# A change to a kernel

A Trainium2 kernel in raw Bass. Each change is traced through the code before it is run; then its result is given, and at the end why.

## The inputs

From the reference program:

~~~python
kernel_name = 'mk_macaron_d1_jaxref_r8_4bf8b1'
~~~

The reference program's inputs, by name, type and shape:

~~~text
L0_attn_x: float32 [4, 512, 256]
L0_attn_Wq: float32 [256, 256]
L0_attn_bq: float32 [256]
L0_attn_Wk: float32 [256, 256]
L0_attn_bk: float32 [256]
L0_attn_Wv: float32 [256, 256]
L0_attn_bv: float32 [256]
L0_attn_Wo: float32 [256, 256]
L0_attn_bo: float32 [256]
L0_ffn_Wg: float32 [8, 256, 256]
L0_ffn_Wu: float32 [8, 256, 256]
L0_ffn_Wd: float32 [8, 256, 256]
L0_ffn_Wr: float32 [256, 8]
L0_ffn_temperature: float32 [1]
~~~

## The kernel

This version passes the check below. Parts that the changes do not touch are left out, as marked.

~~~python
import concourse.bass as bass
from concourse import mybir
from contextlib import ExitStack
F32 = mybir.dt.float32
F32R = mybir.dt.float32r
BF16 = mybir.dt.bfloat16
I32 = mybir.dt.int32
ALU = mybir.AluOpType
ACT = mybir.ActivationFunctionType
AX = mybir.AxisListType
P = 128
BATCH, T, D = 4, 512, 256
E, F = 8, 256
H = 16
HD = D // H
KT = D // P
FT = F // P
NT = BATCH * T // P
QT = T // P
EPS = 1e-5
GOLD = 0.36787944117144233
LOWER = 0.21231792754821915
UPPER = 0.5
MASKED = -1.0e30
RSQRT_SEED = float(0x5F3759DF)
CB = E * FT
NBLOCK = 2 * BATCH
NCH = NBLOCK * CB
LAG = 2
EARLY = 8
WARM = 16
NG, NA = 2, 4
NHID, NHT = 3, 2
NWB, NWD, NSTAGE, NST = 2, 2, 3, 3
GH = 4
GR = H // GH
HT = T // 2
HM = P // HD
Q_PARTS = (0, 0, 0, 1, 1, 2)
K_PARTS = (0, 1, 2, 0, 1, 0)
KROWS = len(Q_PARTS) * HD
SROWS = KROWS + 2
LAYOUT = [[(0, 0, 0)], [(1, 0, 0)], [(0, 1, 0), (0, 3, 384)], [(1, 1, 0), (1, 3, 384)],
          [(0, 2, 0), (1, 2, 256)]]
WHERE = {(h, j): (k, c) for k, row in enumerate(LAYOUT) for h, j, c in row}
PB = len(LAYOUT)
GB = 2 * PB
MASKS = 3
CONSTS = 7
ROUTE_PIECES = 8
NEWTON = 3
STATS_OF = [(0, 1), (1, BATCH)] + 2 * [(b, b + 1) for b in range(BATCH)]
def f32(ap):
    return ap.bitcast(F32)
class Chain:
    def __init__(self, eng, sem):
        self.eng, self.sem, self.count = eng, sem, 0
    def __call__(self, ins):
        self.count += 1
        ins.then_inc(self.sem, 1)
        self.eng.wait_ge(self.sem, self.count)
M0, PERIOD = 27.1, 4.55
BY_POOL = {"sg": (1, 2), "sd": (0, 1)}
def schedule():
    at = []
    def put(t, *items):
        at.extend((t, it) for it in items)
    down, high = {}, {}
# ... lines 69 to 84 left out
        sg = (-9.46, -8.8, 0.4, 3.3, 5.2, 7.6, 9.3, 11.0)[e]
        sd = (0.55, 0.9)[e] if e < NWD else down[FT * (e - NWD) + FT - 1] + 0.42
# ... lines 87 to 146 left out
        head = meet[0] - (9.8 if b else 7.65)
# ... lines 148 to 176 left out
            put(meet[GR] + 2.4 + 0.2 * p, ("t2", b, p))
            put(meet[GR] + 3.0 + 0.5 * p, ("wo", b, p))
    assert len({it for _, it in at}) == len(at)
    return spaced({it: t for t, it in at})
def spaced(t):
    follower = {"qk": "ql", "mt": "mx"}
    moved = True
    while moved:
        moved = False
        uses = sorted((it for it in t if it[0] in RING), key=lambda it: t[it])
        for before, it in zip(uses, uses[NA:]):
            left = t[before] + DELAY[LAST[before[0]]][before[0]] + 0.01
            if t[it] < left:
                if it[0] in follower:
                    t[(follower[it[0]],) + it[1:]] += left - t[it]
                t[it] = left
                moved = True
                break
    return [(x, it) for it, x in t.items()]
DELAY = {
    "act": {"wbp": 0.1, "t": 0.19, "hi": 0.34, "xt": 0.12, "x": 0.12, "route": -0.25, "wt": 0.08, "qk": 0.14, "ql": 0.16, "v": 0.45,
            "max": 0.0, "mt": 0.08, "exp": 0.06, "pv": 0.48, "t2": 0.12},
    "dve": {"small": 0.3, "bias": 0.2, "t": 0.32, "h": 0.19, "add": 0.07, "xt": 0.25, "x": 0.25, "z": 0.38, "qk": 0.26, "ql": 0.26, "max": 0.05,
            "mt": 0.2, "t1": 0.12, "t2": 0.24, "wo": 0.4},
    "pool": {"exp": 0.2},
    "sp": {"wt": 0.2, "ql": 0.4, "add": 0.3},
}
def order_of(at, engine):
    late = DELAY.get(engine, {})
    return [it for _, it in sorted(((t + late.get(it[0], 0.0), it) for t, it in at), key=lambda x: x[0])]
LAST = {k: "act" for k in ("wbp", "wt", "v", "exp", "pv")} | {
    k: "dve" for k in ("bias", "xt", "x", "z", "qk", "max", "mt", "t1", "t2", "wo")}
RING = ("bias", "xt", "z", "wbp", "wt", "x", "qk", "v", "max", "mt", "exp", "pv", "t1", "t2", "wo")
def build(nc, A, out):
    with ExitStack() as ctx:
        def sb(name, shape, dt=F32):
            return ctx.enter_context(nc.sbuf_tensor(name, shape, dt))
        def sem(name):
            return ctx.enter_context(nc.semaphore(name))
        def bank(name):
            return ctx.enter_context(nc.psum_tensor(name, [P, 512], F32))
        def dram(name, shape, dt):
            return nc.dram_tensor(name, shape, dt, kind="Internal").ap()
        at = schedule()
        PE_ORDER, ACT_ORDER, DVE_ORDER, POOL_ORDER, SP_ORDER = (
            order_of(at, e) for e in ("pe", "act", "dve", "pool", "sp"))
        USE = {it: k for k, it in enumerate(it for it in PE_ORDER if it[0] in RING)}
        ends = [it[1] for it in POOL_ORDER if it[0] == "newton" and it[2] == 1 and it[1] > 0]
        STATS_DONE = {("ln", q): ends.index(1 if q < BATCH else q - BATCH + 2) + 1 for q in range(1, NBLOCK)}
        STATS_DONE |= {("aln", b): ends.index(BATCH + 2 + b) + 1 for b in range(BATCH)}
        VAR_DONE = {it[1]: k + 1 for k, it in enumerate(it for it in DVE_ORDER if it[0] == "var")}
        XN_BEFORE, latest = {}, {}
        for it in ACT_ORDER:
            if it[0] in ("ln", "aln"):
                if it[2] in latest:
                    XN_BEFORE[it] = latest[it[2]]
                latest[it[2]] = ("xt" if it[0] == "ln" else "x",) + it[1:]
        x_res = sb("x_res", [P, NT, D])
        wgu_hi = sb("wgu_hi", [P, E, KT, 2 * F], F32R)
        wgu_lo = sb("wgu_lo", [P, E, KT, 2 * F], F32R)
# ... lines 237 to 245 left out
        ident = sb("ident", [P, P])
        rev = sb("rev", [P, QT, E])
        mask = sb("mask", [P, T], BF16)
        stats = sb("stats", [P, NT, 6])
        mv = sb("mv", [P, NT, 2])
        var = sb("var", [P, NT])
# ... lines 252 to 254 left out
        xn = [sb(f"xn{i}", [P, 2, D]) for i in range(2)]
# ... lines 256 to 260 left out
        wb = [sb(f"wb{i}", [P, T]) for i in range(NWB)]
        wt = sb("wt", [QT * E, P])
# ... lines 263 to 279 left out
        junk = sb("junk", [P, NA, T], BF16)
        mx = [sb(f"mx{i}", [P, GH * QT]) for i in range(2)]
# ... lines 282 to 291 left out
        rest = sb("rest", [P, HT])
        def over(name, shape, dt, at):
            return nc.alloc_sbuf_tensor_at(name, shape, dt, offset=at)
        ct_hi = [over(f"ct_hi{i}", [P, KT, HT], F32R, x2_at + 2048 * i) for i in range(2)]
# ... lines 296 to 300 left out
        bv_hi = over("bv_hi", [P, KT, P], F32R, cn_at)
        bv_lo = over("bv_lo", [P, KT, P], F32R, cn_at + 1024)
        minus = over("minus", [96, 2 * NST * GH * T // 96], BF16, x2_at)
        gu = [bank(f"gu{i}") for i in range(NG)]
        dn = [bank(f"dn{i}") for i in range(2)]
        ra = [bank(f"ra{i}") for i in range(NA)]
        wts_dram = dram("wts_rows", (NBLOCK, E, QT, P), F32)
        wd_dram = dram("wd_parts", (E, P, FT * 2 * D), F32)
        qk_dram = dram("qk_parts", (BATCH, 2 * KT, 3, P, T), BF16)
# ... lines 310 to 334 left out
        newton = sem("newton")
        xb_done = sem("xb_done")
        wd_st = [sem(f"wd_st{i}") for i in range(NWD)]
        wd_ld = [sem(f"wd_ld{i}") for i in range(NWD)]
        wb_ld = [sem(f"wb_ld{i}") for i in range(NWB)]
        gu_full = sem("gu_full")
        gu_free = sem("gu_free")
        tanh_done = sem("tanh_done")
        hw_done = sem("hw_done")
        hi_done = sem("hi_done")
        lo_done = sem("lo_done")
        down_done = sem("down_done")
        half_done = sem("half_done")
        x_done = sem("x_done")
        ra_full = sem("ra_full")
        ra_free = [sem(f"ra_free{i}") for i in range(NA)]
        st_done = sem("st_done")
        ln_done = sem("ln_done")
        xhi_done = sem("xhi_done")
# ... lines 354 to 372 left out
        def full(it):
            return USE[it] + 1
        def rbank(it):
            return ra[USE[it] % NA]
        def emptied(it):
            return ra_free[USE[it] % NA], USE[it] // NA + 1
        def hidden(n):
            return first_hid[n] if n < NHID else hid[n % NHID]
        def gate_low(e):
            mine = BY_POOL["sg"]
            return (pool_g_lo, mine.index(e) + 1) if e in mine else (g_lo, e + 1 - sum(k < e for k in mine))
        def down_low(e):
            mine = BY_POOL["sd"]
            return (pool_d_lo, mine.index(e) + 1) if e in mine else (d_lo, e + 1 - sum(k < e for k in mine))
        def loads_of(n, ring, first):
            return sum(1 for k in range(first, n + 1) if k % ring == n % ring)
        with nc.Block() as block:
            @block.tensor
            def _(pe):
                mm = nc.tensor.matmul
                def transpose(o, in_):
                    return nc.tensor.transpose(o, in_, ident[:, :])
                pe.wait_ge(consts, 2)
                for it in PE_ORDER:
                    kind = it[0]
                    if kind in RING:
                        o = rbank(it)
                        if USE[it] >= NA:
                            pe.wait_ge(ra_free[USE[it] % NA], USE[it] // NA)
                    if kind in ("g", "u"):
                        n, c = it[1:]
                        q, e, f, s = n // CB, n % CB // FT, n % FT, kind == "u"
                        k = 2 * n + s
                        if c == 0:
                            if n % CB == 0 and not s:
                                pe.wait_ge(*emptied(("xt", q, 0)))
                                pe.wait_ge(*emptied(("xt", q, 1)))
                            if q == 0 and f == 0 and not s:
                                pe.wait_ge(*gate_low(e))
                            if k >= NG:
                                pe.wait_ge(gu_free, k - NG + 1)
                        b_, col = gu[k % NG][:, :], s * F + f * P
                        w_hi, w_lo = wgu_hi[:, e, c, col:col + P], wgu_lo[:, e, c, col:col + P]
                        mm(b_, w_hi, xt_hi[q % 2][:, c, :], start=c == 0, stop=False)
                        mm(b_, w_lo, xt_hi[q % 2][:, c, :], start=False, stop=False)
                        last = mm(b_, w_hi, xt_lo[q % 2][:, c, :], start=False, stop=c == KT - 1)
                        if c == KT - 1:
                            last.then_inc(gu_full, 1)
                    if kind == "d":
                        n, i = it[1:]
# ... lines 423 to 457 left out
                    if kind == "z":
                        q = it[1]
                        pe.wait_ge(r_lo, 1)
                        for i in range(QT):
                            if i % 2 == 0:
                                pe.wait_ge(*emptied(("xt", q, i // 2)))
                            b_, tok = o[:, i * 2 * E:(i + 1) * 2 * E], slice(i * P, (i + 1) * P)
                            for c in range(KT):
                                mm(b_, xt_hi[q % 2][:, c, tok], wr[:, c, :], start=c == 0, stop=False)
                                last = mm(b_, xt_lo[q % 2][:, c, tok], wr[:, c, :], start=False, stop=c == KT - 1)
                        last.then_inc(ra_full, 1)
                    if kind == "warm":
                        pe.wait_ge(x_in[0], 16)
                        for _ in range(WARM):
                            mm(gu[0][:, 0:P], ident[:, :], ident[:, :], start=True, stop=True)
                    if kind == "wbp":
                        pe.wait_ge(wts_done, 1)
                        for i in range(QT):
                            last = mm(o[:, i * P:(i + 1) * P], wts[:, it[1], i:i + 1].to_broadcast([P, P]), ident[:, :],
                                      start=True, stop=True)
                        last.then_inc(ra_full, 1)
                    if kind == "wt":
                        pe.wait_ge(wts_done, it[1] + 1)
# ... lines 481 to 523 left out
                    if kind == "mt":
                        G = it[1] * GR + it[2]
# ... lines 526 to 539 left out
                    if kind == "pv":
                        b, g = it[1:]
                        G = b * GR + g
# ... lines 543 to 565 left out
            def _(act):
# ... lines 567 to 572 left out
                def normalise(dst, t):
                    return nc.scalar.activation(dst, x_res[:, t, :], ACT.Identity, scale=rstd[:, t:t + 1],
                                                bias=shift[:, t:t + 1])
                for it in ACT_ORDER:
                    kind = it[0]
                    if kind in RING:
                        o, freed = rbank(it), ra_free[USE[it] % NA]
                    if kind in ("xt", "wbp", "wt", "x", "qk", "v", "mt", "exp", "pv", "t2"):
                        act.wait_ge(ra_full, full(it))
                    if kind == "small":
# ... lines 583 to 587 left out
                                          minus[48 * c:48 * (c + 1), :]).then_inc(minus_in, 16)
                    if kind == "bias":
                        act.wait_ge(small_in, 64)
                        for c in range(KT):
                            ins = nc.scalar.activation(bv_hi[:, c, :], ident[:, :], ACT.Identity, scale=0.0, bias=bv[:, c:c + 1])
                        ins.then_inc(bv_done, 1)
                    if kind == "sg":
                        e = it[1]
                        act.wait_ge(stage_in[e % NSTAGE], 48 * (e // NSTAGE + 1))
                        nc.scalar.activation(wgu_hi[:, e, :, :], stage[e % NSTAGE][:, :, 0:2 * F],
                                             ACT.Copy).then_inc(g_hi, 1)
# ... lines 599 to 639 left out
                    if kind == "wt":
# ... lines 641 to 644 left out
                        if q == 0:
                            act.wait_ge(*emptied(it))
                            act.dma_start(wts_dram[q].rearrange("e i t -> (e i) t"), wt[:, :]).then_inc(w_st, 16)
                    if kind == "wbp":
                        nc.scalar.activation(wb[it[1]][:, :], o[:, :], ACT.Copy).then_inc(freed, 1)
                    if kind == "t":
                        n = it[1]
                        act.wait_ge(gu_full, 2 * n + 1)
                        if n >= 2 * NHID:
                            act.wait_ge(lo_done, n - NHID + 1)
                        nc.scalar.activation(hidden(n)[:, :], gu[2 * n % NG][:, :], ACT.Tanh,
                                             scale=0.5).then_inc(tanh_done, 1)
                    if kind == "hi":
                        n = it[1]
                        if n >= NHT:
                            act.wait_ge(down_done, n - NHT + 1)
                        if n < NCH - 1:
                            act.wait_ge(hw_done, n + 1)
                            nc.scalar.activation(ht_hi[n % NHT][:, :], hidden(n)[:, :], ACT.Copy).then_inc(hi_done, 1)
                        else:
                            for m in range(2):
# ... lines 666 to 694 left out
                    if kind == "mt":
                        G = it[1] * GR + it[2]
# ... lines 697 to 699 left out
                    if kind == "mx":
                        G = it[1] * GR + it[2]
# ... lines 702 to 726 left out
            def _(dve):
                link = Chain(dve, own)
                a3 = (slice(None),) * 3
                def wide(ap):
                    return ap.unsqueeze(2).to_broadcast([P, QT, E])
                def best(vals):
                    link(nc.vector.tensor_reduce(out=top[:, :], in_=vals, axis=AX.X, op=ALU.max))
                    link(nc.vector.tensor_tensor(eq[a3], vals, wide(top[:, :]), ALU.is_equal))
                    link(nc.vector.tensor_tensor(eq[a3], eq[a3], rev[a3], ALU.mult))
                    link(nc.vector.tensor_reduce(out=top[:, :], in_=eq[a3], axis=AX.X, op=ALU.max))
                def route_piece(q, k):
# ... lines 738 to 767 left out
                    if k == 7:
                        link(nc.vector.tensor_scalar(sums[:, 3, :], sums[:, 3, :], 1e-8, None, ALU.max))
                        link(nc.vector.reciprocal(sums[:, 3, :], sums[:, 3, :]))
                        if q > 0:
                            dve.wait_ge(ra_full, full(("wt", q - 1)))
                        nc.vector.scalar_tensor_tensor(out=wts[:, :, :].rearrange("p e i -> p i e"), in0=zone[a3],
                                                       scalar=0.25, in1=wide(sums[:, 3, :]), op0=ALU.mult,
                                                       op1=ALU.mult).then_inc(wts_done, 1)
                for it in DVE_ORDER:
                    kind = it[0]
                    if kind in RING:
                        o, freed = rbank(it), ra_free[USE[it] % NA]
                    if kind == "small":
                        dve.wait_ge(r_hi, 1)
                        nc.vector.tensor_tensor(wr[:, :, E:2 * E], stage_r[:, :, :], f32(wr[:, :, 0:E]),
                                                ALU.subtract).then_inc(r_lo, 1)
                        dve.wait_ge(consts, 3)
                        link(nc.vector.reciprocal(half_rt[:, :], temp[:, :]))
                        nc.vector.tensor_scalar(half_rt[:, :], half_rt[:, :], 0.5, None, ALU.mult).then_inc(rt_done, 1)
                    if kind == "bias":
                        dve.wait_ge(bv_done, 1)
# ... lines 789 to 860 left out
                    if kind == "z":
                        dve.wait_ge(ra_full, full(it))
                        nc.vector.tensor_reduce(out=z[a3], in_=o[:, 0:QT * 2 * E].rearrange("p (i s e) -> p i e s", i=QT, s=2),
                                                axis=AX.X, op=ALU.add).then_inc(freed, 1)
                    if kind == "route":
                        route_piece(*it[1:])
                    if kind == "t":
                        n = it[1]
                        tb = hidden(n)[:, :]
                        dve.wait_ge(tanh_done, n + 1)
                        nc.vector.scalar_tensor_tensor(out=tb, in0=tb, scalar=1.0, in1=gu[2 * n % NG][:, :], op0=ALU.add,
                                                       op1=ALU.mult).then_inc(gu_free, 1)
                    if kind == "h":
                        n = it[1]
                        tb, up = hidden(n), gu[(2 * n + 1) % NG]
                        dve.wait_ge(gu_free, 2 * n + 1)
                        if n < NCH - 1:
                            dve.wait_ge(gu_full, 2 * n + 2)
                            nc.vector.tensor_tensor(tb[:, :], tb[:, :], up[:, :], ALU.mult).then_inc(gu_free, 1)
                        else:
                            m = n // FT
                            dve.wait_ge(wb_ld[m % NWB], 16 * (m // NWB))
                            nc.vector.tensor_tensor(tb[:, :], tb[:, :], wb[m % NWB][:, :], ALU.mult).then_inc(last_h, 1)
                            dve.wait_ge(last_h, 1)
                            dve.wait_ge(gu_full, 2 * n + 2)
                            halves = [slice(m * HT, (m + 1) * HT) for m in range(2)]
                            for half in halves:
                                nc.vector.tensor_tensor(tb[:, half], tb[:, half], up[:, half], ALU.mult).then_inc(last_h, 1)
                            for k, half in enumerate(halves):
                                dve.wait_ge(last_hi, k + 1)
# ... lines 891 to 920 left out
                    if kind == "max":
                        b, g, s = it[1:]
                        w = (s % QT + 1) * P
                        if b + g + s == 0:
                            dve.wait_ge(consts, 5)
                        dve.wait_ge(ra_full, full(it))
                        nc.vector.tensor_tensor_reduce(out=junk[:, USE[it] % NA, 0:w], in0=o[:, 0:w], in1=mask[:, T - w:T], scale=1.0,
                                                       scalar=-3.0e38, op0=ALU.add, op1=ALU.max,
                                                       accum_out=mx[(b * GR + g) % 2][:, s:s + 1]).then_inc(freed, 1)
                    if kind == "mt":
                        dve.wait_ge(mh_done, it[1] * GR + it[2] + 1)
                        nc.vector.tensor_tensor(mp[:, 1, :], o[0:GH * QT, 0:P], mp[:, 0, :], ALU.subtract).then_inc(freed, 1)
                    if kind == "t1":
                        b, g = it[1:]
# ... lines 935 to 953 left out
            def _(pool):
# ... lines 955 to 966 left out
                def keep_causal(view, n):
                    nc.gpsimd.affine_select(out=view, in_=view, compare_op=ALU.is_ge, fill=0.0, base=0,
                                            pattern=[[0, n], [1, P]], channel_multiplier=-1).then_inc(mk_done, 1)
                link = Chain(pool, newton)
                for it in POOL_ORDER:
# ... lines 972 to 997 left out
                    if kind == "sd" and it[1] in BY_POOL["sd"]:
                        e = it[1]
                        pool.wait_ge(d_hi, e + 1)
                        nc.gpsimd.tensor_tensor(wd[e % NWD][:, :, D:2 * D], stage[e % NSTAGE][:, :, 2 * F:2 * F + D],
                                                f32(wd[e % NWD][:, :, 0:D]), ALU.subtract).then_inc(pool_d_lo, 1)
                    if kind == "hi" and it[1] < NCH - 1:
                        n = it[1]
                        m = n // FT
                        tb = hidden(n)[:, :]
                        pool.wait_ge(gu_free, 2 * n + 2)
                        if m < NWB:
                            pool.wait_ge(*emptied(("wbp", m)))
                        else:
                            pool.wait_ge(wb_ld[m % NWB], 16 * (m // NWB))
                        nc.gpsimd.tensor_tensor(tb, tb, wb[m % NWB][:, :], ALU.mult).then_inc(hw_done, 1)
                    if kind == "lo" and it[1] < NCH - 1:
                        n = it[1]
                        pool.wait_ge(hi_done, n + 1)
                        nc.gpsimd.tensor_tensor(ht_lo[n % NHT][:, :], hidden(n)[:, :], f32(ht_hi[n % NHT][:, :]),
                                                ALU.subtract).then_inc(lo_done, 1)
                    if kind == "exp" and it[3] % PB == PB - 1:
                        pr = it[3] // PB
# ... lines 1020 to 1100 left out
def kernel(**inputs):
# ... lines 1102 to 1104 left out
    def raw(name):
        return np.asarray(inputs["L0_" + name])
    def row(name):
        return np.ascontiguousarray(np.broadcast_to(raw(name)[None, :], (P, raw(name).shape[0])))
# ... lines 1109 to 1125 left out
    A = {n: nc.dram_tensor("in_" + n, a.shape, mybir.dt.from_np(a.dtype), kind="ExternalInput").ap()
         for n, a in arrays.items()}
    out = nc.dram_tensor("out_x", (BATCH * T, D), F32, kind="ExternalOutput").ap()
# ... lines 1129 to 1132 left out
~~~

## The check

Each version is built for the chip and then run in the instruction-level simulator with its race detector on. The run must end, and the outputs must be finite and agree with the reference within bounds. A version can fail by a data race, a semaphore race, a deadlock, NaN or inf, wrong values, a read of memory that it has not written, or a refusal by the build. The simulator fills memory that was never written with NaN and refuses most reads of bytes that still belong to an earlier tile.

## Change 1, to the kernel above

~~~diff
--- before.py
+++ after.py
@@ -29,7 +29,7 @@
 LAG = 2
 EARLY = 8
 WARM = 16
-NG, NA = 2, 4
+NBANK, NA, NG = 6, 4, 3
 NHID, NHT = 3, 2
 NWB, NWD, NSTAGE, NST = 2, 2, 3, 3
 GH = 4
@@ -60,7 +60,7 @@
         ins.then_inc(self.sem, 1)
         self.eng.wait_ge(self.sem, self.count)
 M0, PERIOD = 27.1, 4.55
-BY_POOL = {"sg": (1, 2), "sd": (0, 1)}
+BY_POOL = {"sg": (1, 2), "sd": ()}
 def schedule():
     at = []
     def put(t, *items):
@@ -177,36 +177,283 @@
             put(meet[GR] + 2.4 + 0.2 * p, ("t2", b, p))
             put(meet[GR] + 3.0 + 0.5 * p, ("wo", b, p))
     assert len({it for _, it in at}) == len(at)
-    return spaced({it: t for t, it in at})
-def spaced(t):
-    follower = {"qk": "ql", "mt": "mx"}
-    moved = True
-    while moved:
-        moved = False
-        uses = sorted((it for it in t if it[0] in RING), key=lambda it: t[it])
-        for before, it in zip(uses, uses[NA:]):
-            left = t[before] + DELAY[LAST[before[0]]][before[0]] + 0.01
-            if t[it] < left:
-                if it[0] in follower:
-                    t[(follower[it[0]],) + it[1:]] += left - t[it]
-                t[it] = left
-                moved = True
-                break
-    return [(x, it) for it, x in t.items()]
-DELAY = {
-    "act": {"wbp": 0.1, "t": 0.19, "hi": 0.34, "xt": 0.12, "x": 0.12, "route": -0.25, "wt": 0.08, "qk": 0.14, "ql": 0.16, "v": 0.45,
-            "max": 0.0, "mt": 0.08, "exp": 0.06, "pv": 0.48, "t2": 0.12},
-    "dve": {"small": 0.3, "bias": 0.2, "t": 0.32, "h": 0.19, "add": 0.07, "xt": 0.25, "x": 0.25, "z": 0.38, "qk": 0.26, "ql": 0.26, "max": 0.05,
-            "mt": 0.2, "t1": 0.12, "t2": 0.24, "wo": 0.4},
-    "pool": {"exp": 0.2},
-    "sp": {"wt": 0.2, "ql": 0.4, "add": 0.3},
-}
-def order_of(at, engine):
-    late = DELAY.get(engine, {})
-    return [it for _, it in sorted(((t + late.get(it[0], 0.0), it) for t, it in at), key=lambda x: x[0])]
-LAST = {k: "act" for k in ("wbp", "wt", "v", "exp", "pv")} | {
+    return {it: t for t, it in at}
+RING = ("bias", "xt", "z", "wbp", "wt", "x", "qk", "v", "max", "mt", "exp", "pv", "t1", "t2", "wo")
+FREED_BY = {k: "act" for k in ("wbp", "wt", "v", "exp", "pv")} | {
     k: "dve" for k in ("bias", "xt", "x", "z", "qk", "max", "mt", "t1", "t2", "wo")}
-RING = ("bias", "xt", "z", "wbp", "wt", "x", "qk", "v", "max", "mt", "exp", "pv", "t1", "t2", "wo")
+FIRST = {"dve": {"t": -1.0, "h": -1.0, "max": 0.0, "sg": 0.0, "sd": 0.0, "stats": -0.2, "route": -0.5},
+         "act": {"t": -1.0, "hi": -0.8, "exp": 0.0, "sg": 0.0, "sd": 0.0},
+         "pool": {"exp": -0.3, "newton": -0.6, "xb": 0.0},
+         "pe": {}, "sp": {}}
+BEFORE = {"dve": -0.6, "act": -0.5, "pool": -0.5, "pe": 0.0, "sp": 0.0}
+AFTER_END = {"pe": 0.25, "act": 0.15, "dve": 0.12, "pool": 0.12, "sp": 0.0}
+FREE_ORDER = ("stats", "var", "newton", "ln", "aln", "wb")
+class Plan:
+    def __init__(self, target):
+        self.target, self.ops, self.next = target, {}, {}
+    def add(self, eng, item, length, *needs, port=False, takes=None, frees=None, holds=None, lets=None, kb=0, more=0.0, then=()):
+        key = (eng,) + item
+        self.ops[key] = dict(eng=eng, item=item, length=length, needs=[n for n in needs if n], port=port, takes=takes, frees=frees,
+                             holds=holds, lets=lets, kb=kb, more=more, then=list(then),
+                             rank=self.target[item] + FIRST[eng].get(item[0], BEFORE[eng]))
+    def run(self, start):
+        last = {}
+        for key in sorted(self.ops, key=lambda k: (k[0], k[1], k[2:])):
+            o = self.ops[key]
+            if o["item"][0] in FREE_ORDER:
+                continue
+            kind = (key[0], key[1])
+            o["follows"] = last.get(kind)
+            last[kind] = key
+        waits, ready, after = {}, {}, {}
+        for key, o in self.ops.items():
+            pre = o["needs"] + o["then"] + ([o["follows"]] if o.get("follows") else [])
+            for n in pre:
+                assert n in self.ops, (key, n)
+                after.setdefault(n, []).append((key, n in o["needs"]))
+            waits[key], ready[key] = len(pre), 0.0
+        open_ = {e: [k for k in self.ops if k[0] == e and waits[k] == 0] for e in start}
+        free = dict(start)
+        busy_port = {"dve": 0.0, "pool": 0.0}
+        bank_free, bank_turn, in_use = [0.0] * NBANK, [0] * NBANK, {"g": 0, "r": 0}
+        held = {}
+        pipe = 0.0
+        BANK, TURN = {}, {}
+        order = {e: [] for e in start}
+        def earliest(key):
+            o = self.ops[key]
+            e = o["eng"]
+            t = max(free[e], ready[key])
+            if o["port"]:
+                t = max(t, busy_port["pool" if e == "dve" else "dve"])
+            if o["takes"]:
+                side = "g" if o["takes"][0] in "gu" else "r"
+                if in_use[side] >= (NG if side == "g" else NA):
+                    return None
+                spare = [x for x in bank_free if x is not None]
+                if not spare:
+                    return None
+                t = max(t, min(spare))
+            if o["holds"] is not None:
+                if held.get(o["holds"], 0.0) is None:
+                    return None
+                t = max(t, held.get(o["holds"], 0.0))
+            return t
+        left = len(self.ops)
+        while left:
+            best = None
+            for e in start:
+                times = [(earliest(k), k) for k in open_[e]]
+                times = [x for x in times if x[0] is not None]
+                if not times:
+                    continue
+                t0 = min(times)[0]
+                t, key = min((x for x in times if x[0] <= t0 + 0.1), key=lambda x: (self.ops[x[1]]["rank"], x[1]))
+                if best is None or t < best[0]:
+                    best = (t, key)
+            assert best, [(e, open_[e][:4]) for e in start]
+            t, key = best
+            o = self.ops[key]
+            e = o["eng"]
+            open_[e].remove(key)
+            order[e].append(o["item"])
+            left -= 1
+            end = free[e] = t + o["length"]
+            if o["port"]:
+                busy_port[e] = end
+            done = end + AFTER_END[e]
+            if o["kb"]:
+                pipe = max(end + 1.8, pipe) + o["kb"] / 230.0
+                done = pipe
+            done += o["more"]
+            if o["takes"]:
+                side = "g" if o["takes"][0] in "gu" else "r"
+                b = min((x, i) for i, x in enumerate(bank_free) if x is not None)[1]
+                bank_free[b] = None
+                in_use[side] += 1
+                BANK[o["takes"]], TURN[o["takes"]] = b, bank_turn[b]
+                bank_turn[b] += 1
+            if o["frees"]:
+                side = "g" if o["frees"][0] in "gu" else "r"
+                bank_free[BANK[o["frees"]]] = done
+                in_use[side] -= 1
+            if o["holds"] is not None:
+                held[o["holds"]] = None
+            if o["lets"] is not None:
+                held[o["lets"]] = done
+            self.ops[key]["at"] = t
+            for k, timed in after.get(key, ()):
+                waits[k] -= 1
+                if timed:
+                    ready[k] = max(ready[k], done)
+                if waits[k] == 0:
+                    open_[k[0]].append(k)
+        return order, BANK, TURN
+def plan():
+    target = schedule()
+    p = Plan(target)
+    def add(eng, item, *a, **k):
+        if eng == FREED_BY.get(item[0]):
+            k["frees"] = item
+        if eng == "pe" and item[0] in RING:
+            k["takes"] = item
+        p.add(eng, item, *a, **k)
+    last_of = {q: ("pe", "u", CB * (q + 1) - 1, 1) for q in range(NBLOCK)}
+    for b in range(BATCH):
+        add("sp", ("ldx", b), 0.45, kb=512)
+    for e in range(E):
+        low = [("pool" if e in BY_POOL[w] else "dve", w, e) for w in ("sg", "sd")]
+        old = [("pool" if e - NSTAGE in BY_POOL[w] else "dve", w, e - NSTAGE) for w in ("sg", "sd")] if e >= NSTAGE else []
+        add("sp", ("ld", e), 1.5, *old, kb=768)
+        add("act", ("sg", e), 1.0, ("sp", "ld", e))
+        add(low[0][0], ("sg", e), 2.4 if low[0][0] == "pool" else 1.15, ("act", "sg", e), port=True)
+        add("act", ("sd", e), 0.53, ("sp", "ld", e), ("pe", "d", FT * (e - NWD) + FT - 1, QT - 1) if e >= NWD else None,
+            ("sp", "wds", e - NWD) if e >= NWD else None)
+        add(low[1][0], ("sd", e), 1.25 if low[1][0] == "pool" else 0.6, ("act", "sd", e), port=True)
+        add("sp", ("wds", e), 0.45, low[1], kb=512)
+    for k in range(2):
+        old = [("pool" if E + k - NSTAGE in BY_POOL[w] else "dve", w, E + k - NSTAGE) for w in ("sg", "sd")]
+        add("sp", ("la", k), 1.0, *old, kb=512)
+        add("act", ("sa", k), 1.06, ("sp", "la", k))
+        add("dve", ("sa", k), 1.2, ("act", "sa", k), port=True)
+    add("act", ("small",), 1.4)
+    add("dve", ("small",), 0.5, ("act", "small"))
+    add("pe", ("warm",), 0.42 * WARM, ("sp", "ldx", 0))
+    add("act", ("bias",), 0.7, ("pool", "lo", NHID - 1))
+    add("dve", ("bias",), 1.0, ("act", "bias"), ("pe", "bias"))
+    add("pe", ("bias",), 0.71, ("act", "bias"), ("dve", "sa", 1), more=0.8)
+    for n in range(NCH):
+        q, m = n // CB, n // FT
+        head = [("dve", "xt", q, 0), ("dve", "xt", q, 1)] if n % CB == 0 else []
+        low = [("pool" if m in BY_POOL["sg"] else "dve", "sg", m)] if q == 0 and n % FT == 0 else []
+        add("pe", ("g", n, 0), 0.70, *head, *low, takes=("g", n), then=[("pe", "u", n - 1, 1)] if n else [])
+        add("pe", ("g", n, 1), 0.70)
+        add("pe", ("u", n, 0), 0.70, takes=("u", n), then=[("pe", "g", n, 1)])
+        add("pe", ("u", n, 1), 0.70)
+        add("act", ("t", n), 0.5, ("pe", "g", n, 1), ("pool", "lo", n - NHID) if n >= 2 * NHID else None)
+        add("dve", ("t", n), 0.6, ("act", "t", n), frees=("g", n))
+        add("dve", ("h", n), 0.6, ("dve", "t", n), ("pe", "u", n, 1), frees=("u", n))
+        add("pool", ("hi", n), 1.25, ("dve", "h", n), ("sp", "wb", m) if m >= NWB else ("act", "wbp", m), port=True)
+        add("act", ("hi", n), 0.53, ("pool", "hi", n), ("pe", "d", n - NHT, QT - 1) if n >= NHT else None)
+        add("pool", ("lo", n), 1.25, ("act", "hi", n), port=True)
+        if n % FT or q == 0 and m < 0:
+            ready = []
+        elif q == 0:
+            ready = [("pool" if m in BY_POOL["sd"] else "dve", "sd", m)]
+        else:
+            ready = [("sp", "wdl", m)]
+        if n % CB == 0 and q > 0:
+            ready.append(("dve", "add", q - 1))
+        for i in range(QT):
+            add("pe", ("d", n, i), 0.355, *([("pool", "lo", n)] + ready if i == 0 else []))
+    for q in range(NBLOCK):
+        add("dve", ("add", q), 1.25, ("pe", "d", CB * (q + 1) - 1, QT - 1))
+        if q >= BATCH:
+            add("sp", ("add", q), 0.9, ("dve", "add", q))
+    for m in range(NWB, NBLOCK * E):
+        store = ("act", "wt", 0) if m < E else ("sp", "wt", m // E)
+        add("sp", ("wb", m), 0.4, store, ("pool", "hi", FT * (m - NWB) + FT - 1), kb=256)
+    for m in range(E, NBLOCK * E):
+        add("sp", ("wdl", m), 0.4, ("sp", "wds", m % E), ("pe", "d", FT * (m - NWD) + FT - 1, QT - 1), kb=512)
+    for k in range(len(STATS_OF)):
+        batches = range(*STATS_OF[k])
+        pieces = [("stats", k, j) for j in range(2 * len(batches))]
+        for j, it in enumerate(pieces):
+            b = batches[j // 2]
+            if k < 2:
+                needs = [("sp", "ldx", b)]
+            elif k < BATCH + 2:
+                needs = [("dve", "wo", b, 0), ("dve", "wo", b, 1)]
+            else:
+                needs = [("dve", "add", b)]
+            add("dve", it, 0.8, *needs, ("dve",) + pieces[j - 1] if j else None)
+        add("dve", ("var", k), 0.4 + 0.3 * len(batches), ("dve",) + pieces[-1])
+        eng = "pool" if k else "dve"
+        add(eng, ("newton", k, 0), 2.3 if k else 1.2, ("dve", "var", k), port=True)
+        add(eng, ("newton", k, 1), 1.7 if k else 0.8, (eng, "newton", k, 0), port=True)
+    for q in range(NBLOCK):
+        k = min(q, 1) if q < BATCH else q - BATCH + 2
+        for m in range(2):
+            mine = "dve" if (q, m) == (0, 1) else "act"
+            add(mine, ("ln", q, m), 0.75 if mine == "dve" else 1.0, ("pool" if k else "dve", "newton", k, 1),
+                (("act" if m else "dve"), "ln", q - 1, m) if q > 1 and m == 0 and False else None, holds=("xn", m))
+            add("pe", ("xt", q, m), 0.45, (mine, "ln", q, m), last_of[q - 2] if q > 1 else None, lets=("xn", m))
+            add("act", ("xt", q, m), 0.5, ("pe", "xt", q, m))
+            add("dve", ("xt", q, m), 0.6, ("act", "xt", q, m))
+        add("pe", ("z", q), 1.8, ("dve", "xt", q, 0), ("dve", "xt", q, 1), ("dve", "small"))
+        add("dve", ("z", q), 0.22, ("pe", "z", q), ("act", "route", q - 1, 0) if q else None)
+        add("act", ("route", q, 0), 0.25, ("dve", "z", q))
+        length = (0.8, 0.9, 0.45, 0.9, 0.75, 0.5, 0.55, 0.65)
+        for k in range(ROUTE_PIECES):
+            needs = [("act", "route", q, 0)] if k == 0 else [("dve", "route", q, k - 1)]
+            if k == 0 and q:
+                needs.append(("dve", "route", q - 1, ROUTE_PIECES - 1))
+            if k == 4:
+                needs.append(("act", "route", q, 1))
+            if k == 7 and q:
+                needs.append(("pe", "wt", q - 1))
+            add("dve", ("route", q, k), length[k], *needs, port=True)
+        add("act", ("route", q, 1), 0.35, ("dve", "route", q, 0))
+        add("pe", ("wt", q), 0.12, ("dve", "route", q, ROUTE_PIECES - 1))
+        add("act", ("wt", q), 0.7 if q == 0 else 0.2, ("pe", "wt", q), ("sp" if q > 1 else "act", "wt", q - 1) if q else None,
+            kb=16 if q == 0 else 0)
+        if q:
+            add("sp", ("wt", q), 0.4, ("act", "wt", q), kb=16)
+    for m in range(NWB):
+        add("pe", ("wbp", m), 0.95, ("dve", "route", 0, ROUTE_PIECES - 1))
+        add("act", ("wbp", m), 0.5, ("pe", "wbp", m))
+    for b in range(BATCH):
+        k = BATCH + 2 + b
+        for m in range(2):
+            add("act", ("aln", b, m), 1.0, ("pool", "newton", k, 1), holds=("xn", m))
+            add("pool", ("xb", b, m), 1.25, ("act", "aln", b, m), ("dve", "bias"), port=True)
+            add("pe", ("x", b, m), 0.45, ("act", "aln", b, m), lets=("xn", m))
+            add("act", ("x", b, m), 0.5, ("pe", "x", b, m), ("pe", "wo", b - 2, 1) if b > 1 else None)
+            add("dve", ("x", b, m), 0.6, ("act", "x", b, m))
+            for u in range(4):
+                k8 = b * 8 + m * 4 + u
+                two = ((k8 - 2) // 8, (k8 - 2) // 4 % 2, (k8 - 2) % 4) if k8 >= 2 else None
+                one = ((k8 - 1) // 8, (k8 - 1) // 4 % 2, (k8 - 1) % 4) if k8 >= 1 else None
+                add("pe", ("qk", b, m, u), 0.71, ("dve", "x", b, m), ("dve", "sa", 1))
+                add("act", ("qk", b, m, u), 0.4, ("pe", "qk", b, m, u), ("sp", "ql") + two if two else None)
+                add("dve", ("qk", b, m, u), 0.45, ("act", "qk", b, m, u), ("dve", "ql") + one if one else None)
+                add("act", ("ql", b, m, u), 0.35, ("dve", "qk", b, m, u))
+                add("dve", ("ql", b, m, u), 0.55, ("act", "ql", b, m, u), port=True)
+                add("sp", ("ql", b, m, u), 0.4, ("dve", "ql", b, m, u), kb=192)
+            add("pe", ("v", b, m), 1.42, ("dve", "x", b, m), ("dve", "sa", 1), ("pe", "qk", b, 1, 3) if m else None)
+            add("act", ("v", b, m), 0.5, ("pe", "v", b, m), ("pe", "pv", b - 1, GR - 1) if b else None)
+        for g in range(GR):
+            G = b * GR + g
+            def ago(k):
+                return ((G - k) // GR, (G - k) % GR)
+            slot = ("pe", "exp") + ago(NST) + (GB - 1,) if G >= NST else None
+            add("sp", ("st", b, g), 5.0, ("sp", "ql", b, 1, 1 if g < 2 else 3), slot, kb=768)
+            width = (0.11, 0.118, 0.175, 0.232)
+            time = (0.31, 0.44, 0.57, 0.70)
+            for k in range(GH * QT):
+                add("pe", ("max", b, g, k), width[k % QT], ("sp", "st", b, g), ("pe", "mt") + ago(2) if G >= 2 else None)
+                add("dve", ("max", b, g, k), time[k % QT], ("pe", "max", b, g, k))
+            add("pe", ("mt", b, g), 0.12, ("dve", "max", b, g, GH * QT - 1))
+            add("act", ("mt", b, g), 0.22, ("pe", "mt", b, g), ("act", "mx") + ago(1) if G else None)
+            add("dve", ("mt", b, g), 0.25, ("act", "mt", b, g))
+            add("act", ("mx", b, g), 1.0, ("dve", "mt", b, g), slot, kb=8)
+            row = (0.232, 0.232, 0.285, 0.285, 0.236)
+            for r in range(GB):
+                add("pe", ("exp", b, g, r), row[r % PB], ("act", "mx", b, g))
+                add("act", ("exp", b, g, r), 0.5, ("pe", "exp", b, g, r), ("pe", "pv") + ago(1) if G else None)
+                if r % PB == PB - 1:
+                    add("pool", ("exp", b, g, r), 1.4, ("act", "exp", b, g, r), port=True)
+            add("pe", ("pv", b, g), 2.42, ("pool", "exp", b, g, GB - 1), ("act", "v", b, 0), ("act", "v", b, 1))
+            add("act", ("pv", b, g), 0.5, ("pe", "pv", b, g), ("pe", "t1") + ago(1) if G else None)
+            add("pe", ("t1", b, g), 0.45, ("act", "pv", b, g), ("pe", "t2", b - 1, 1) if g == 0 and b else None)
+            add("dve", ("t1", b, g), 0.7, ("pe", "t1", b, g))
+        for m in range(2):
+            add("pe", ("t2", b, m), 0.45, ("dve", "t1", b, GR - 1))
+            add("act", ("t2", b, m), 0.5, ("pe", "t2", b, m), ("pe", "v", b + 1, 1) if b + 1 < BATCH else None)
+            add("dve", ("t2", b, m), 0.6, ("act", "t2", b, m))
+            add("pe", ("wo", b, m), 1.42, ("dve", "t2", b, m))
+            add("dve", ("wo", b, m), 0.6, ("pe", "wo", b, m), ("pool", "xb", b, m))
+    return p.run({"pe": 1.6, "act": 4.9, "dve": 0.5, "pool": 4.1, "sp": 0.8})
 def build(nc, A, out):
     with ExitStack() as ctx:
         def sb(name, shape, dt=F32):
@@ -217,19 +464,22 @@
             return ctx.enter_context(nc.psum_tensor(name, [P, 512], F32))
         def dram(name, shape, dt):
             return nc.dram_tensor(name, shape, dt, kind="Internal").ap()
-        at = schedule()
-        PE_ORDER, ACT_ORDER, DVE_ORDER, POOL_ORDER, SP_ORDER = (
-            order_of(at, e) for e in ("pe", "act", "dve", "pool", "sp"))
+        order, BANK, TURN = plan()
+        PE_ORDER, ACT_ORDER, DVE_ORDER, POOL_ORDER, SP_ORDER = (order[e] for e in ("pe", "act", "dve", "pool", "sp"))
         USE = {it: k for k, it in enumerate(it for it in PE_ORDER if it[0] in RING)}
+        MAX_USE = {it: k for k, it in enumerate(it for it in DVE_ORDER if it[0] == "max")}
+        MAX_AT = list(MAX_USE)
         ends = [it[1] for it in POOL_ORDER if it[0] == "newton" and it[2] == 1 and it[1] > 0]
         STATS_DONE = {("ln", q): ends.index(1 if q < BATCH else q - BATCH + 2) + 1 for q in range(1, NBLOCK)}
         STATS_DONE |= {("aln", b): ends.index(BATCH + 2 + b) + 1 for b in range(BATCH)}
         VAR_DONE = {it[1]: k + 1 for k, it in enumerate(it for it in DVE_ORDER if it[0] == "var")}
         XN_BEFORE, latest = {}, {}
         for it in ACT_ORDER:
-            if it[0] in ("ln", "aln"):
+            if it[0] in ("ln", "aln") and it != ("ln", 0, 1):
                 if it[2] in latest:
                     XN_BEFORE[it] = latest[it[2]]
+                elif it[2] == 1:
+                    XN_BEFORE[it] = ("xt", 0, 1)
                 latest[it[2]] = ("xt" if it[0] == "ln" else "x",) + it[1:]
         x_res = sb("x_res", [P, NT, D])
         wgu_hi = sb("wgu_hi", [P, E, KT, 2 * F], F32R)
@@ -301,9 +551,8 @@
         bv_hi = over("bv_hi", [P, KT, P], F32R, cn_at)
         bv_lo = over("bv_lo", [P, KT, P], F32R, cn_at + 1024)
         minus = over("minus", [96, 2 * NST * GH * T // 96], BF16, x2_at)
-        gu = [bank(f"gu{i}") for i in range(NG)]
         dn = [bank(f"dn{i}") for i in range(2)]
-        ra = [bank(f"ra{i}") for i in range(NA)]
+        ra = [bank(f"ra{i}") for i in range(NBANK)]
         wts_dram = dram("wts_rows", (NBLOCK, E, QT, P), F32)
         wd_dram = dram("wd_parts", (E, P, FT * 2 * D), F32)
         qk_dram = dram("qk_parts", (BATCH, 2 * KT, 3, P, T), BF16)
@@ -338,7 +587,6 @@
         wd_ld = [sem(f"wd_ld{i}") for i in range(NWD)]
         wb_ld = [sem(f"wb_ld{i}") for i in range(NWB)]
         gu_full = sem("gu_full")
-        gu_free = sem("gu_free")
         tanh_done = sem("tanh_done")
         hw_done = sem("hw_done")
         hi_done = sem("hi_done")
@@ -347,7 +595,7 @@
         half_done = sem("half_done")
         x_done = sem("x_done")
         ra_full = sem("ra_full")
-        ra_free = [sem(f"ra_free{i}") for i in range(NA)]
+        ra_free = [sem(f"ra_free{i}") for i in range(NBANK)]
         st_done = sem("st_done")
         ln_done = sem("ln_done")
         xhi_done = sem("xhi_done")
@@ -373,9 +621,9 @@
         def full(it):
             return USE[it] + 1
         def rbank(it):
-            return ra[USE[it] % NA]
+            return ra[BANK[it]]
         def emptied(it):
-            return ra_free[USE[it] % NA], USE[it] // NA + 1
+            return ra_free[BANK[it]], TURN[it] + 1
         def hidden(n):
             return first_hid[n] if n < NHID else hid[n % NHID]
         def gate_low(e):
@@ -397,21 +645,21 @@
                     kind = it[0]
                     if kind in RING:
                         o = rbank(it)
-                        if USE[it] >= NA:
-                            pe.wait_ge(ra_free[USE[it] % NA], USE[it] // NA)
+                        if TURN[it] > 0:
+                            pe.wait_ge(ra_free[BANK[it]], TURN[it])
                     if kind in ("g", "u"):
                         n, c = it[1:]
                         q, e, f, s = n // CB, n % CB // FT, n % FT, kind == "u"
-                        k = 2 * n + s
+                        use = (kind, n)
                         if c == 0:
                             if n % CB == 0 and not s:
                                 pe.wait_ge(*emptied(("xt", q, 0)))
                                 pe.wait_ge(*emptied(("xt", q, 1)))
                             if q == 0 and f == 0 and not s:
                                 pe.wait_ge(*gate_low(e))
-                            if k >= NG:
-                                pe.wait_ge(gu_free, k - NG + 1)
-                        b_, col = gu[k % NG][:, :], s * F + f * P
+                            if TURN[use] > 0:
+                                pe.wait_ge(ra_free[BANK[use]], TURN[use])
+                        b_, col = rbank(use)[:, :], s * F + f * P
                         w_hi, w_lo = wgu_hi[:, e, c, col:col + P], wgu_lo[:, e, c, col:col + P]
                         mm(b_, w_hi, xt_hi[q % 2][:, c, :], start=c == 0, stop=False)
                         mm(b_, w_lo, xt_hi[q % 2][:, c, :], start=False, stop=False)
@@ -469,7 +717,7 @@
                     if kind == "warm":
                         pe.wait_ge(x_in[0], 16)
                         for _ in range(WARM):
-                            mm(gu[0][:, 0:P], ident[:, :], ident[:, :], start=True, stop=True)
+                            mm(ra[0][:, 0:P], ident[:, :], ident[:, :], start=True, stop=True)
                     if kind == "wbp":
                         pe.wait_ge(wts_done, 1)
                         for i in range(QT):
@@ -576,7 +824,7 @@
                 for it in ACT_ORDER:
                     kind = it[0]
                     if kind in RING:
-                        o, freed = rbank(it), ra_free[USE[it] % NA]
+                        o, freed = rbank(it), ra_free[BANK[it]]
                     if kind in ("xt", "wbp", "wt", "x", "qk", "v", "mt", "exp", "pv", "t2"):
                         act.wait_ge(ra_full, full(it))
                     if kind == "small":
@@ -588,6 +836,7 @@
                                           minus[48 * c:48 * (c + 1), :]).then_inc(minus_in, 16)
                     if kind == "bias":
                         act.wait_ge(small_in, 64)
+                        act.wait_ge(lo_done, NHID)
                         for c in range(KT):
                             ins = nc.scalar.activation(bv_hi[:, c, :], ident[:, :], ACT.Identity, scale=0.0, bias=bv[:, c:c + 1])
                         ins.then_inc(bv_done, 1)
@@ -652,7 +901,7 @@
                         act.wait_ge(gu_full, 2 * n + 1)
                         if n >= 2 * NHID:
                             act.wait_ge(lo_done, n - NHID + 1)
-                        nc.scalar.activation(hidden(n)[:, :], gu[2 * n % NG][:, :], ACT.Tanh,
+                        nc.scalar.activation(hidden(n)[:, :], rbank(("g", n))[:, :], ACT.Tanh,
                                              scale=0.5).then_inc(tanh_done, 1)
                     if kind == "hi":
                         n = it[1]
@@ -776,7 +1025,7 @@
                 for it in DVE_ORDER:
                     kind = it[0]
                     if kind in RING:
-                        o, freed = rbank(it), ra_free[USE[it] % NA]
+                        o, freed = rbank(it), ra_free[BANK[it]]
                     if kind == "small":
                         dve.wait_ge(r_hi, 1)
                         nc.vector.tensor_tensor(wr[:, :, E:2 * E], stage_r[:, :, :], f32(wr[:, :, 0:E]),
@@ -868,15 +1117,15 @@
                         n = it[1]
                         tb = hidden(n)[:, :]
                         dve.wait_ge(tanh_done, n + 1)
-                        nc.vector.scalar_tensor_tensor(out=tb, in0=tb, scalar=1.0, in1=gu[2 * n % NG][:, :], op0=ALU.add,
-                                                       op1=ALU.mult).then_inc(gu_free, 1)
+                        nc.vector.scalar_tensor_tensor(out=tb, in0=tb, scalar=1.0, in1=rbank(("g", n))[:, :], op0=ALU.add,
+                                                       op1=ALU.mult).then_inc(ra_free[BANK["g", n]], 1)
                     if kind == "h":
                         n = it[1]
-                        tb, up = hidden(n), gu[(2 * n + 1) % NG]
-                        dve.wait_ge(gu_free, 2 * n + 1)
+                        tb, up = hidden(n), rbank(("u", n))
+                        dve.wait_ge(*emptied(("g", n)))
                         if n < NCH - 1:
                             dve.wait_ge(gu_full, 2 * n + 2)
-                            nc.vector.tensor_tensor(tb[:, :], tb[:, :], up[:, :], ALU.mult).then_inc(gu_free, 1)
+                            nc.vector.tensor_tensor(tb[:, :], tb[:, :], up[:, :], ALU.mult).then_inc(ra_free[BANK["u", n]], 1)
                         else:
                             m = n // FT
                             dve.wait_ge(wb_ld[m % NWB], 16 * (m // NWB))
@@ -923,8 +1172,11 @@
                         w = (s % QT + 1) * P
                         if b + g + s == 0:
                             dve.wait_ge(consts, 5)
+                        k = MAX_USE[it]
+                        if k >= NA:
+                            dve.wait_ge(*emptied(MAX_AT[k - NA]))
                         dve.wait_ge(ra_full, full(it))
-                        nc.vector.tensor_tensor_reduce(out=junk[:, USE[it] % NA, 0:w], in0=o[:, 0:w], in1=mask[:, T - w:T], scale=1.0,
+                        nc.vector.tensor_tensor_reduce(out=junk[:, k % NA, 0:w], in0=o[:, 0:w], in1=mask[:, T - w:T], scale=1.0,
                                                        scalar=-3.0e38, op0=ALU.add, op1=ALU.max,
                                                        accum_out=mx[(b * GR + g) % 2][:, s:s + 1]).then_inc(freed, 1)
                     if kind == "mt":
@@ -1004,7 +1256,7 @@
                         n = it[1]
                         m = n // FT
                         tb = hidden(n)[:, :]
-                        pool.wait_ge(gu_free, 2 * n + 2)
+                        pool.wait_ge(*emptied(("u", n)))
                         if m < NWB:
                             pool.wait_ge(*emptied(("wbp", m)))
                         else:
~~~

### Trace

1. Hunks in order.
   - Constants: `NG` 2 to 3, new `NBANK = 6`, and `BY_POOL["sd"]` becomes `()`.
   - `spaced`, `DELAY`, `order_of` and `LAST` go. `Plan` and `plan()` produce per-engine orders plus `BANK` and `TURN`.
   - `build`: `MAX_USE`, `MAX_AT`, and a new `XN_BEFORE` rule for `xn[1]`.
   - PSUM: `gu` is removed and `ra` has six banks. Semaphore `gu_free` is removed and `ra_free` has six entries.
   - PE: ring and g/u waits use `TURN`; warm writes `ra[0]`.
   - ACT: the bias item waits `lo_done >= NHID`; tanh reads `rbank(("g", n))`.
   - DVE: `t` and `h` increment `ra_free` of their bank; `max` indexes `junk` by `k % NA` with an added wait.
   - Pool: `hi` waits `emptied(("u", n))`.

2. PSUM space. Before: 2 + 2 + 4 = 8 banks of 2 KiB. After: `dn` 2 plus `ra` 6, again 8 banks. That fills the 16 KiB per partition exactly. `junk` keeps its shape, and no SBUF buffer is added in the printed lines.

3. Does each use of a bank get the right turn? `bank_turn[b]` starts at 0 and is stored before it is incremented. The first use has `TURN` 0 and no wait. The second has `TURN` 1 and waits for `ra_free[b] >= 1`. A consumer's `emptied` returns `TURN + 1`, so the first release is value 1. A middle use with turn 7 waits for 7 and is released at 8. The plan gives a bank away only after the freeing operation is scheduled, since `bank_free[b] = None` until `frees`. Numbers and order agree.

4. Keys. `("g", n, 0)` carries `takes=("g", n)`, and `("g", n, 1)` takes nothing. PE uses `use = (kind, n)`, the same key. `o["takes"][0] in "gu"` is substring containment. Kinds "g" and "u" match, while "xt", "t1" and "qk" do not. The bounds are at most 3 g/u and 4 ring banks, drawn from 6.

5. Is `gu_full` still in order g0, u0, g1, u1? Consumers wait for `2 * n + 1` and `2 * n + 2`. `("g", n, 0)` comes after `("u", n-1, 1)` through `then`, and `("u", n, 0)` after `("g", n, 1)`. The `follows` chain sorts (n, c) numerically. For n = 0 the counts are 1 and 2; for n = 64 they are 129 and 130; the last n = 127 gives 255 and 256. The order holds.

6. Can increments from two engines on one `ra_free[b]` meet a wait wrongly? ACT frees wbp, wt, v, exp and pv; DVE frees the rest. PE waits for turn k before writing use k, and use k's consumer increments only after a PE completion. So increment k+1 is ordered after increment k through PE. `h` waits on `emptied(("g", n))`, which DVE's own `t` meets, and this orders the in-place read of `hidden(n)`.

7. The last chunk: `h` for n = 127 increments `last_h` in the printed part, not `ra_free`. A later taker of that bank would hang. All `z` and `wt` items precede the `wb` loads that block 7 needs: `sp wb` needs `("sp", "wt", 7)`, and the `hi` items depend on it. `t(127)` needs `lo(124)`, but `u(127)` itself is limited only by banks. Three banks hold g/u, so u(127) needs earlier `h` results, and those follow `t` and `lo(n-3)`. Thus `wt(7)` lies well before it. No attention use remains either, because the block 7 statistics need `wo`. Nothing takes the bank afterwards.

8. Warm writes `ra[0]` without a turn. Could a ring use of bank 0 precede it? Warm needs only `ldx 0`. The first ring item, `xt(0, m)`, needs stats, var, newton and ln, which themselves start after `ldx 0`. PE is therefore given warm first. Transposes into bank 0 come later on the same PE queue, and the Trainium skill says matmuls start and complete in program order.

9. Accumulation. Chunks c = 0 and c = 1 of g may have other PE work between them. That work goes to other banks, because bank g is held until `t`. `start` clears bits only in its own 2 KiB bank, so the partial sum survives. TensorE and its consumers on one bank are kept apart by the full and free waits, and ScalarE and VectorE on bank g by DVE's wait for `tanh_done`; `xt` is freed by DVE after the ACT read in the plan.

10. `junk`: previously the slot followed `USE % NA`, tied to the bank turn. Now k = 4 reuses slot 0 and waits `emptied(MAX_AT[0])`, incremented by the DVE instruction that wrote slot 0. The last use waits on the one four earlier. This gives an explicit same-engine wait for the write-after-write.

11. `xn[1]`: DVE performs `ln(0, 1)`, which is absent from `ACT_ORDER` now. The new `elif` gives the first ACT use of index 1 the predecessor `("xt", 0, 1)`. Index 0's first use is `ln(0, 0)`, with no predecessor. `holds` and `lets` keep later uses behind the PE transpose, so the wait cannot close a cycle.

12. Bias: `bv_hi` lies at `cn_at`, and the new `lo_done >= 3` suggests `first_hid` shares bytes there. The plan lists `("pool", "lo", NHID - 1)` as a need, so the third `lo` is scheduled earlier. No deadlock follows.

13. `BY_POOL["sd"] = ()`: `down_low(e)` falls to `(d_lo, e + 1)`. The pool branch never fires, and DVE `sd` items are added for all eight e. `pool_d_lo` then has no printed wait that is reachable.

14. Deadlock overall: each engine's order is a topological order of the plan. These printed waits have a plan edge or are implied: `xt` emptied, `gate_low`, `lo_done`, `down_done`, `wb_ld` in Pool's `hi`, and `wt` for route piece 7. For `wb_ld`, `sp wb` needs the previous two-back `hi`. Waits in omitted lines cannot be compared.

15. Can plan edges lack a real wait? DVE `z(q)` has a need on `act route(q-1, 0)`, while the printed handler waits only for `ra_full`. If DVE `route(q-1, 0)` comes earlier in DVE order, its omitted wait may cover the read. For q = 1, xt(1) needs the statistics of three batches, so z(1) is likely later. Whether ACT `route(1, 0)` could overwrite what route(0) pieces still read lies in omitted lines. This stays open, as do `ln_done` counts for freely ordered `ln`/`aln` and newton halves of different k interleaving.

16. `ACT t2` needs `("pe", "v", b+1, 1)`, and `ct_hi` lies at `x2_at`. Its handler is omitted; the printed `ra_full` wait covers v only if PE issues v first. This is the same sort of open risk.

17. Weighing: no printed line fails. The shared bank ring, the greatest new access, is closed by `pe.wait_ge(ra_free[BANK[use]], TURN[use])`. What remains is reordering over aliased buffers in lines left out, where a fault would appear as a data race. The added waits in steps 10 to 12 show the implied orders being replaced. The forecast is a pass, with a data race as the main alternative.

Verdict before the run: it passes the check (chance of passing: 66 in 100).

### Result

The version passed the check.

## Why change 1 passed

A near version failed with a data race:

~~~text
PsumBankConflict: PSUM bank conflict (core 0): DVE READ(ra5) and the earlier PE WRITE(ra5) both use PSUM bank 7, partitions 0-31, and nothing orders them: the earlier instruction is PE instruction #58 and engine DVE is only synchronized with PE instructions through #55.
Prior Instruction I-133 :  PE Matmult out=[dt.float32@ra5_set:[[512, 128], [1, 512]]] in=[dt.float32r@xt_lo0_set+512:[[1024, 128], [1, 512]], dt.float32r@wgu_hi_set+768:[[8192, 128], [1, 128]]] start_tensor_calc=False stop_tensor_calc=True tile_size=(128, 128) tile_position=(0, 0)  update:S[gu_full]++1
[cut]
~~~

From that version to this one:

~~~diff
--- before.py
+++ after.py
@@ -192,8 +192,8 @@
     def __init__(self, target):
         self.target, self.ops, self.next = target, {}, {}
-    def add(self, eng, item, length, *needs, port=False, takes=None, frees=None, holds=None, lets=None, kb=0, more=0.0):
+    def add(self, eng, item, length, *needs, port=False, takes=None, frees=None, holds=None, lets=None, kb=0, more=0.0, then=()):
         key = (eng,) + item
         self.ops[key] = dict(eng=eng, item=item, length=length, needs=[n for n in needs if n], port=port, takes=takes, frees=frees,
-                             holds=holds, lets=lets, kb=kb, more=more,
+                             holds=holds, lets=lets, kb=kb, more=more, then=list(then),
                              rank=self.target[item] + FIRST[eng].get(item[0], BEFORE[eng]))
     def run(self, start):
@@ -208,5 +208,5 @@
         waits, ready, after = {}, {}, {}
         for key, o in self.ops.items():
-            pre = [n for n in o["needs"]] + ([o["follows"]] if o.get("follows") else [])
+            pre = o["needs"] + o["then"] + ([o["follows"]] if o.get("follows") else [])
             for n in pre:
                 assert n in self.ops, (key, n)
@@ -327,9 +327,8 @@
         head = [("dve", "xt", q, 0), ("dve", "xt", q, 1)] if n % CB == 0 else []
         low = [("pool" if m in BY_POOL["sg"] else "dve", "sg", m)] if q == 0 and n % FT == 0 else []
-        add("pe", ("g", n, 0), 0.70, *head, *low, takes=("g", n))
-        p.ops["pe", "g", n, 0]["follows"] = None
-        add("pe", ("g", n, 1), 0.70, ("pe", "g", n, 0))
-        add("pe", ("u", n, 0), 0.70, ("pe", "g", n, 1), takes=("u", n))
-        add("pe", ("u", n, 1), 0.70, ("pe", "u", n, 0))
+        add("pe", ("g", n, 0), 0.70, *head, *low, takes=("g", n), then=[("pe", "u", n - 1, 1)] if n else [])
+        add("pe", ("g", n, 1), 0.70)
+        add("pe", ("u", n, 0), 0.70, takes=("u", n), then=[("pe", "g", n, 1)])
+        add("pe", ("u", n, 1), 0.70)
         add("act", ("t", n), 0.5, ("pe", "g", n, 1), ("pool", "lo", n - NHID) if n >= 2 * NHID else None)
         add("dve", ("t", n), 0.6, ("act", "t", n), frees=("g", n))
~~~

The most fragile count is `gu_full`, one semaphore shared by all g and u results. Tanh waits for `2 * n + 1` and `h` waits for `2 * n + 2`. Those values name the right matmul only if PE issues g0, u0, g1, u1 and so on. With three g/u banks, a planner may start g(1) before u(0) ends.

In this version `then=[("pe", "u", n - 1, 1)]` on g(n, 0) and `then=[("pe", "g", n, 1)]` on u(n, 0) fix that order, because `pre = o["needs"] + o["then"]` counts them as predecessors.

The near version ordered g among the g items and u after its own g, but nothing put g(n) behind u(n-1, 1). Its message shows PE #58 writing ra5 with `wgu_hi_set+768` and `xt_lo0_set+512`. That offset is 512 for c = 1 plus 256 for u, so it is the last matmul of u(0). DVE was synchronized only through #55, three matmuls earlier, likely the last one of g(1, 1), whose increment met the wait for 2. The DVE read is likely `h` of chunk 0.

The rule that a bank needs ordered access comes from the message and from the Trainium skill's page on PSUM. The rule that a count which has to name one particular matmul, as `2 * n + 1` does, is safe only in a fixed producer order comes from the code.

The trace in hindsight. The forecast was right. Step 5 decided it: it took `gu_full` as a count and found the two `then` edges that hold it in order, the very lines that the near version lacks. The last step nevertheless named the shared bank ring, closed by the wait on `TURN`, as the greatest new access. That wait protects bank reuse and could not have stopped the near version's fault.



Steps 11, 12, 14, 15 and 16 rested partly on left-out handlers or on a guess about shared bytes. The pass settles the doubts of steps 15 and 16 (routing buffers, `ln_done` counts, newton halves, the `t2` alias) for this schedule in the simulator. It settles nothing about the chip.

To carry over. When a planner replaces a fixed issue order and one semaphore counts completions of several kinds of item, check that the plan forces the exact sequence that each numeric wait assumes, not only the data dependencies.
